# A change to a kernel

A Trainium2 kernel in raw Bass. Each change is traced through the code before it is run; then its result is given, and at the end why.

## The inputs

The reference program's inputs, by name, type and shape:

~~~text
L0_attn_a_x: float32 [8, 512, 128]
L0_attn_a_w_qkv: float32 [384, 128]
L0_attn_a_b_qkv: float32 [384]
L0_attn_a_w_out: float32 [128, 128]
L0_attn_a_b_out: float32 [128]
L0_attn_b_Wq: float32 [128, 128]
L0_attn_b_Wk: float32 [128, 128]
L0_attn_b_Wv: float32 [128, 128]
L0_attn_b_Wo: float32 [128, 128]
L0_ffn_w_gate: int32 [384, 128]
L0_ffn_w_up: int32 [384, 128]
L0_ffn_w_down: int32 [128, 384]
~~~

## The kernel

This version passes the check below. Parts that the changes do not touch are left out, as marked.

~~~python
import math
from contextlib import ExitStack
import concourse.bass as bass
from concourse import mybir
ALU = mybir.AluOpType
ACT = mybir.ActivationFunctionType
F32 = mybir.dt.float32
BF16 = mybir.dt.bfloat16
I32 = mybir.dt.int32
AX_X = mybir.AxisListType.X
P = 128
EPS = 1e-5
NEG = -1e30
QSCALE = 8.0 ** -0.5
CLIP = 1e-8
LOG_CLIP = math.log(CLIP)
DMA = 16
def hybrid_block(nc, x, w_qkv, b_qkv, w_out, b_out, wq_b, wk_b, wv_b, wo_b, w_gate, w_up, w_down, out):
    B, T, D = x.shape
    H, HD = 16, D // 16
    NT = T // P
    FC = w_gate.shape[0] // P
    RATIO = min(8, max(1, T // 64))
    L = T // RATIO
    GPT = P // RATIO
    HH = min(128, int(T * 0.1))
    NK = L + HH
    HPO = H // 2
    assert D == P and T == 512 and NK <= P
    Q_PART = (0, 0, 1, 1, 0, 2)
    K_PART = (0, 1, 0, 1, 2, 0)
    NPAIR = len(Q_PART)
    AL = 4
    A_SC = AL + NPAIR * HD
    A_MX = A_SC + 3
    B_SC = NPAIR * HD
    B_MX = B_SC + 3
    TILES = (((0, 0),), ((1, 0), (3, T - P)), ((2, 0),))
    WIDTH = (T, T, T - 2 * P)
    with ExitStack() as ctx:
        def sb(name, shape, dt=F32):
            return ctx.enter_context(nc.sbuf_tensor(name, shape, dt))
        def sem(name):
            return ctx.enter_context(nc.semaphore(name))
        bank = [ctx.enter_context(nc.psum_tensor(f"bank{i}", [P, 512], F32)) for i in range(8)]
# ... lines 46 to 83 left out
        k_stacks = sb("k_stacks", [P, H, T], BF16)
        qst = [q_stacks[64 * s:64 * s + 64, :, :] for s in range(2)]
        kst = [k_stacks[64 * s:64 * s + 64, :, :] for s in range(2)]
        nm = [sb(f"nm{s}", [P, NT, H]) for s in range(2)]
        qsm = sb("qsm", [64, H, T], BF16)
# ... lines 89 to 91 left out
        vA = sb("vA", [P, NT, H, HD + 1])
        pT = [sb(f"pT{i}", [P, sum(WIDTH)]) for i in range(2)]
        rzo = [sb(f"rzo{s}", [P, HPO, NT]) for s in range(2)]
        o = [sb(f"o{s}", [P, NT, P]) for s in range(2)]
# ... lines 96 to 118 left out
        NE = 8
        E = setup[:, :].rearrange("p (n t) -> p n t", n=NE)
        alibi = sb("alibi", [1, AL + 1, T], BF16)
        junk = sb("junk", [P, T])
        spare = sb("spare", [P, 1])
        nmB = sb("nmB", [P, H, NT])
        Z = sb("Z", [P, H, NT])
        lnZ = sb("lnZ", [P, H, NT])
        thr = sb("thr", [P, H, NT])
        acc = sb("acc", [P, H, NT])
# ... lines 129 to 139 left out
        sel = sb("sel", [P, NT, HH])
        kcat = sb("kcat", [P, NK])
        krest = sb("krest", [P, NK])
        kcp = sb("kcp", [P, 3, NK], BF16)
        kcst = sb("kcst", [64, H, NK], BF16)
        vcat = sb("vcat", [P, H, HD])
        vsm = sb("vsm", [P, H, HD + 1])
        p2 = [sb(f"p2_{i}", [P, T]) for i in range(2)]
        part_dram = [nc.dram_tensor(f"part_dram{s}", [B, P, 2, 3, T], BF16, kind="Internal").ap() for s in range(2)]
        x2_dram = nc.dram_tensor("x2_dram", [B, T, D], F32, kind="Internal").ap()
        nm_dram = [nc.dram_tensor(f"nm_dram{s}", [H, 3, T], BF16, kind="Internal").ap() for s in range(2)]
        kcp_dram = nc.dram_tensor("kcp_dram", [P, 3, NK], BF16, kind="Internal").ap()
# ... lines 152 to 188 left out
        s_mrow = [sem(f"maxima_rows_loaded{s}") for s in range(2)]
        s_s2 = [sem(f"scores_minus_max{s}") for s in range(2)]
        s_p = [sem(f"probabilities{s}") for s in range(2)]
        s_pv = [sem(f"heads_weighted{s}") for s in range(2)]
        s_rzo = [sem(f"sums_inverted{s}") for s in range(2)]
        s_o = [sem(f"heads_normalised{s}") for s in range(2)]
# ... lines 195 to 217 left out
        s_rden = sem("compressed_denominators_inverted")
        s_cat = sem("compressed_in_place")
        s_bs = sem("full_scores")
        s_bm = sem("full_maxima")
        s_be = sem("full_exponentials")
        s_bz = sem("full_log_sums")
        s_bt = sem("clip_thresholds")
        s_bn = sem("entropy_sums")
        s_brz = sem("full_sums_inverted")
        s_bi = sem("influences")
        s_imp = sem("importance_steps")
        s_dg = sem("importance_diagonals")
# ... lines 230 to 237 left out
        PT_AT = {0: 0, 1: T, 3: T + T - P, 2: 2 * T}
        def stack_rows(st_, j, base):
            return st_[base + j * HD:base + (j + 1) * HD, :, :]
        with nc.Block() as block:
            @block.sync
            def _(sp):
# ... lines 244 to 262 left out
                for r in range(AL):
                    sp.dma_start(qst[0][r:r + 1, :, :], q_rows[r].broadcast_to([1, H, T])).then_inc(s_rows, DMA)
                    sp.dma_start(kst[0][r:r + 1, :, :], k_rows[r].broadcast_to([1, H, T])).then_inc(s_rows, DMA)
                for r in range(3):
                    sp.dma_start(kst[0][A_SC + r:A_SC + r + 1, :, :], ones_row).then_inc(s_rows, DMA)
                    sp.dma_start(kcst[B_SC + r:B_SC + r + 1, :, :],
                                 alibi[:, AL:AL + 1, 0:NK].broadcast_to([1, H, NK])).then_inc(s_rows, DMA)
                sp.wait_ge(s_rows, (2 * AL + 6) * DMA)
            @block.gpsimd
# ... lines 272 to 307 left out
            def _(act):
                act.preload_act_table_set("natural_log_exp_and_others")
                for n, dst in enumerate((wqkvT[:, 0:P], wqkvT[:, P:2 * P], wqkvT[:, 2 * P:3 * P], woutT[:, :])):
                    act.wait_ge(s_wtr, n + 1)
                    act.activation(dst, bank[n][:, 0:P], ACT.Copy).then_inc(s_wev, 1)
                for i, w in enumerate((wgT, wuT, wdT)):
                    for c in range(FC):
                        n = 4 + i * FC + c
                        act.wait_ge(s_wtr, n + 1)
                        act.activation(w[:, c, :], bank[n % 8][:, 0:P], ACT.Copy).then_inc(s_wev, 1)
            @block.vector
            def _(dve):
                dve.wait_ge(s_const, 3)
                dve.tensor_copy(iota_f[:, :], iota_i[:, :]).then_inc(s_cdve, 1)
                dve.tensor_copy(alibi[:, 0:AL, :], alibi_i[:, :, :]).then_inc(s_cdve, 1)
                dve.wait_ge(s_w, 14 * DMA)
                dve.tensor_scalar(bqs[:, :], bqk[:, 0:1], QSCALE, None, ALU.mult).then_inc(s_cdve, 1)
                dve.tensor_scalar(wfp[:, :, :], wint[:, :, :], 1.0 / 127.0, None, ALU.mult).then_inc(s_wfp, 1)
            @block.tensor
            def _(pe):
                pe.wait_ge(s_const, 3)
                pe.wait_ge(s_w, 14 * DMA)
                for n in range(4):
                    pe.transpose(bank[n][:, 0:P], wload[:, n, :], identf[:, :]).then_inc(s_wtr, 1)
                pe.wait_ge(s_wfp, 1)
                for i in range(3):
                    for c in range(FC):
                        n = 4 + i * FC + c
                        if n >= 8:
                            pe.wait_ge(s_wev, n - 7)
                        pe.transpose(bank[n % 8][:, 0:P], wfp[:, i, c * P:(c + 1) * P], identf[:, :]).then_inc(s_wtr, 1)
                pe.wait_ge(s_wev, 4 + 3 * FC)
        RING = (bank[0], bank[1], bank[2], bank[6])
        RN = len(RING)
        INFL_AT = HPO * NT * (HD + 1)
        NMAIN = NT * H
        infl_ps = bank[5][:, INFL_AT:INFL_AT + NMAIN]
        A2_AT = 8
        S2_AT = 42
        def a2_tiles(n):
            return [u for u in range(3 * H) if A2_AT + (2 * u) // 3 == n]
        def s1_heads(n):
            return range(2 * n, 2 * n + 2) if n < H // 2 else ()
        def s2_heads(n):
            return range(2 * (n - S2_AT), 2 * (n - S2_AT) + 2) if S2_AT <= n < S2_AT + H // 2 else ()
        CAUSAL = (((3, 0),), ((0, 0), (2, P)), ((1, 0),))
        def one_pass(i, a, p, m, s):
            with nc.Block() as block:
                @block.sync
                def _(sp):
                    if p:
                        sp.dma_start(xs[0][:, :, :],
                                     x[bass.ds(i + 1, 1), :, :].rearrange("a (t p) d -> p (a t) d", p=P)
                                     ).then_inc(s_xin, DMA)
                    if s:
                        for j, pt in enumerate(Q_PART):
                            sp.dma_start(qsm[j * HD:(j + 1) * HD, :, :],
                                         part_dram[1][bass.ds(i - 2, 1), :, 0, pt, :].rearrange(
                                             "a (h d) t -> (a d) h t", d=HD)).then_inc(s_qsm, DMA)
                        sp.dma_start(x2s[:, :, :],
                                     x2_dram[bass.ds(i - 2, 1), :, :].rearrange("a (t p) d -> p (a t) d", p=P)
                                     ).then_inc(s_x2ld, DMA)
                        sp.wait_ge(s_ka, 2)
                        sp.wait_ge(s_kp, 2)
                        sp.dma_start(kcp_dram, kcp[:, :, :]).then_inc(s_kd, DMA)
                        sp.wait_ge(s_kd, DMA)
                        for j, pt in enumerate(K_PART):
                            sp.dma_start(stack_rows(kcst, j, 0),
                                         kcp_dram[:, pt, :].rearrange("(h d) t -> d h t", d=HD)).then_inc(s_kc, DMA)
                    if m:
                        sp.wait_ge(s_hi[1], 4)
                        sp.wait_ge(s_rest[1], 4)
# ... lines 380 to 382 left out
                        sp.wait_ge(s_pd[1], DMA)
                        for k, (stk, parts) in enumerate(((qst[1], Q_PART), (kst[1], K_PART))):
                            for j, pt in enumerate(parts):
                                sp.dma_start(stack_rows(stk, j, 0),
                                             part_dram[1][bass.ds(i - 1, 1), :, k, pt, :].rearrange(
                                                 "a (h d) t -> (a d) h t", d=HD)).then_inc(s_stack[1], DMA)
                    def max_rows(s_, stk, base):
                        sp.wait_ge(s_mp[s_], 2)
                        sp.dma_start(nm_dram[s_], nmp[s_][:, :, :]).then_inc(s_nd[s_], DMA)
                        sp.wait_ge(s_nd[s_], DMA)
                        sp.dma_start(stk[base:base + 3, :, :], nm_dram[s_].rearrange("h r t -> r h t")
                                     ).then_inc(s_mrow[s_], DMA)
                    if a:
                        max_rows(0, qst[0], A_SC)
                    if s:
                        max_rows(1, qsm, B_SC)
                    if a:
                        sp.wait_ge(s_xr[2], 1)
                        sp.dma_start(x2_dram[bass.ds(i, 1), :, :].rearrange("a (t p) d -> p (a t) d", p=P),
                                     xs[2][:, :, :]).then_inc(s_x2st, DMA)
                    if p:
# ... lines 404 to 407 left out
                        if a:
                            sp.wait_ge(s_s2[0], 3 * H)
                        for k, (stk, parts) in enumerate(((qst[0], Q_PART), (kst[0], K_PART))):
                            for j, pt in enumerate(parts):
                                sp.dma_start(stack_rows(stk, j, AL),
# ... lines 413 to 424 left out
                def _(pool):
                    def ln(u):
                        pool.wait_ge(s_mv[u], 1)
                        pool.tensor_tensor(ve[u][:, :], mv[u][:, :, 1], eps[:, :], ALU.add).then_inc(s_ve[u], 1)
                        pool.wait_ge(s_ve[u], 1)
                        pool.tensor_tensor(rstd[u][:, :], ve[u][:, :], neghalf[:, :], ALU.pow).then_inc(s_rs[u], 1)
                    def rests(k):
                        pool.wait_ge(s_hi[k], 1)
                        for c in range(2):
                            if c:
                                pool.wait_ge(s_hi[k], 2)
                            pool.tensor_tensor(rest[k][:, c, :], qf[k][:, c, :], part[k][:, c, 0, :], ALU.subtract
                                               ).then_inc(s_rest[k], 1)
                    def lows(k):
                        for c in range(2):
                            pool.wait_ge(s_hi[k], 3 + c)
                            pool.tensor_tensor(part[k][:, c, 2, :], rest[k][:, c, :], part[k][:, c, 1, :],
                                               ALU.subtract).then_inc(s_rest[k], 1)
                    def max_rest(k):
                        pool.wait_ge(s_ma[k], 2)
                        pool.tensor_tensor(nmr[k][:, :], nmf[k][:, :], nmp[k][:, 0, :], ALU.subtract
                                           ).then_inc(s_mp[k], 1)
                    def max_low(k):
                        pool.wait_ge(s_ma[k], 3)
                        pool.tensor_tensor(nmp[k][:, 2, :], nmr[k][:, :], nmp[k][:, 1, :], ALU.subtract
                                           ).then_inc(s_mp[k], 1)
# ... lines 451 to 455 left out
                    if m:
# ... lines 457 to 459 left out
                        for c in range(2):
                            pool.wait_ge(s_vt[1], c + 1)
                            pool.tensor_tensor(kw[:, c, :, :], ktok[:, c, :, :], ktok[:, c, :, :], ALU.mult
                                               ).then_inc(s_sq, 1)
                    for n in range(NMAIN):
                        if m:
                            h, t = n // NT, n % NT
                            pool.wait_ge(s_bz, n + 1)
                            pool.tensor_tensor(thr[:, h, t:t + 1], lnZ[:, h, t:t + 1], nmB[:, h, t:t + 1],
                                               ALU.subtract).then_inc(s_bt, 1)
                        if a and n == 1:
# ... lines 471 to 495 left out
                def _(act):
                    def ln(u, ps):
                        act.wait_ge(s_xt[u], 1)
                        act.activation(xnT[u // 2][:, :], ps[:, :], ACT.Copy).then_inc(s_xe[u], 1)
                    def qk(k, c, ps):
                        act.wait_ge(s_proj[k], c + 1)
                        if k == 0 and c == 0 and m:
                            act.wait_ge(s_rest[1], 4)
                        if k == 0:
                            act.activation(qf[k][:, c, :], ps[:, :], ACT.Identity,
                                           bias=bqk[:, 1:2] if c else bqs[:, 0:1],
                                           scale=1.0 if c else QSCALE).then_inc(s_qf[k], 1)
                        else:
                            act.activation(qf[k][:, c, :], ps[:, :], ACT.Copy, scale=1.0 if c else QSCALE
                                           ).then_inc(s_qf[k], 1)
                    def high(k, c):
                        act.wait_ge(s_qf[k], c + 1)
                        if k == 0 and c == 0 and m:
                            act.wait_ge(s_pd[1], DMA)
                        act.activation(part[k][:, c, 0, :], qf[k][:, c, :], ACT.Copy).then_inc(s_hi[k], 1)
                    def mid(k, c):
                        act.wait_ge(s_rest[k], c + 1)
                        act.activation(part[k][:, c, 1, :], rest[k][:, c, :], ACT.Copy).then_inc(s_hi[k], 1)
                    def max_high(k):
                        act.wait_ge(s_mt[k], 1)
                        act.activation(nmf[k][:, :], bank[7][0:H, :], ACT.Copy).then_inc(s_ma[k], 1)
                        act.wait_ge(s_ma[k], 1)
                        act.activation(nmp[k][:, 0, :], nmf[k][:, :], ACT.Copy).then_inc(s_ma[k], 1)
                    def max_mid(k):
                        act.wait_ge(s_mp[k], 1)
                        act.activation(nmp[k][:, 1, :], nmr[k][:, :], ACT.Copy).then_inc(s_ma[k], 1)
                    def out_t(k, ps):
                        act.wait_ge(s_ot[k], 1)
                        act.activation(oT[k][:, :], ps[:, :], ACT.Copy).then_inc(s_oe[k], 1)
                    def gate(k, c, ps):
                        act.wait_ge(s_g[k], c + 1)
                        act.activation(gated[:, k, c, :], ps[:, :], ACT.Copy).then_inc(s_gc[k], 1)
                    def silu(k):
                        act.wait_ge(s_gc[k], FC)
                        act.activation(gated[:, k, :, :], gated[:, k, :, :], ACT.Silu).then_inc(s_sil[k], 1)
                        act.preload_act_table_set("natural_log_exp_and_others")
                    if s:
                        act.activation(kcp[:, 0, :], kcat[:, :], ACT.Copy).then_inc(s_ka, 1)
                        act.activation(vsm[0:NK, :, 0:HD], vcat[0:NK, :, :], ACT.Copy).then_inc(s_vs, 1)
                        act.wait_ge(s_kp, 1)
                        act.activation(kcp[:, 1, :], krest[:, :], ACT.Copy).then_inc(s_ka, 1)
                    if m:
                        ln(2, bank[6])
                        qk(1, 0, bank[6])
                        qk(1, 1, bank[6])
                        high(1, 0)
                        high(1, 1)
                        act.wait_ge(s_proj[1], 3)
                        act.activation(ktok[:, 0, :, :].rearrange("p t d -> p (t d)"), bank[6][:, :], ACT.Copy
                                       ).then_inc(s_vt[1], 1)
                        mid(1, 0)
                        act.wait_ge(s_proj[1], 4)
                        act.activation(ktok[:, 1, :, :].rearrange("p t d -> p (t d)"), bank[6][:, :], ACT.Copy
                                       ).then_inc(s_vt[1], 1)
                        mid(1, 1)
                        act.wait_ge(s_n2, 2)
                        act.activation(nln[:, :, :, :], ncl[:, :, :, :], ACT.Ln).then_inc(s_root, 1)
                        act.wait_ge(s_root, 1)
                        act.activation(nroot[:, :, :, :], nln[:, :, :, :], ACT.Exp, scale=0.5).then_inc(s_root, 1)
                        for c in range(2):
                            act.wait_ge(s_nnm, c + 1)
                            act.activation(ew[:, c, :], bank[6][0:H, :], ACT.Exp, bias=nnm[:, c:c + 1],
                                           accum_out=zw[:, c:c + 1]).then_inc(s_ew, 1)
                        for c in range(2):
                            act.wait_ge(s_ew, c + 1)
                            act.wait_ge(s_rzw, c + 1)
                            act.activation(ew[:, c, :], ew[:, c, :], ACT.Copy, scale=rzw[:, c:c + 1]
                                           ).then_inc(s_wn, 1)
                        act.wait_ge(s_wt, 1)
                        act.activation(wt[:, :, :, :].rearrange("p i t h -> p (i t h)"), bank[6][:, 0:2 * NT * H],
                                       ACT.Copy).then_inc(s_wte, 1)
                        act.wait_ge(s_wte, 1)
                        act.activation(wrep[:, :, :].rearrange("p t (h d) -> p (t h) d", d=HD),
                                       wt[:, 0, :, :].rearrange("p t (h a) -> p (t h) a", a=1).broadcast_to(
                                           [P, NT * H, HD]), ACT.Copy).then_inc(s_wrep, 1)
                    for n in range(NMAIN):
                        if m:
                            h, t = n // NT, n % NT
                            act.wait_ge(s_bm, n + 1)
                            if n >= NE:
                                act.wait_ge(s_bn, n - NE + 1)
                                act.wait_ge(s_bi, h - 1)
                            act.activation(E[:, n % NE, :], RING[n % RN][:, :], ACT.Exp, bias=nmB[:, h, t:t + 1],
                                           accum_out=Z[:, h, t:t + 1]).then_inc(s_be, 1)
                            act.wait_ge(s_be, n + 1)
                            act.activation(lnZ[:, h, t:t + 1], Z[:, h, t:t + 1], ACT.Ln, scale=CLIP
                                           ).then_inc(s_bz, 1)
                        if a:
                            if n == 0:
                                max_high(0)
                            if n == 1:
                                max_mid(0)
                            for u in a2_tiles(n):
                                h, c = u // 3, u % 3
                                if h >= 2:
                                    act.wait_ge(s_pv[0], h - 1)
                                act.wait_ge(s_s2[0], u + 1)
                                act.activation(pT[h % 2][:, c * T:c * T + WIDTH[c]], bank[3 + u % 2][:, 0:WIDTH[c]],
                                               ACT.Exp).then_inc(s_p[0], 1)
                        if s:
                            if n == 9:
                                max_high(1)
                            if n == 10:
                                max_mid(1)
                            for h in s2_heads(n):
                                if h >= 2:
                                    act.wait_ge(s_pv[1], h - 1)
                                act.wait_ge(s_s2[1], h + 1)
                                act.activation(p2[h % 2][0:NK, :], bank[3 + h % 2][0:NK, :], ACT.Exp
                                               ).then_inc(s_p[1], 1)
                        if a:
                            if n == 42:
                                out_t(0, bank[7])
                            if n == 47:
                                ln(1, bank[7])
                            if 48 <= n < 48 + FC:
                                gate(0, n - 48, bank[7])
                            if n == 48 + FC:
                                silu(0)
                        if s:
                            if n == 52:
                                out_t(1, bank[3])
                            if n == 56:
                                ln(3, bank[3])
                            if 57 <= n < 57 + FC:
                                gate(1, n - 57, bank[3])
                            if n == 57 + FC:
                                silu(1)
                        if p:
                            if n == 57:
                                ln(0, bank[7])
                            if n == 58:
                                qk(0, 0, bank[7])
                            if n == 59:
                                qk(0, 1, bank[7])
                                high(0, 0)
                            if n == 60:
                                high(0, 1)
                            if n == 61:
                                mid(0, 0)
                            if n == 62:
                                mid(0, 1)
                @block.vector
                def _(dve):
                    def stats(u):
                        for t in range(NT):
                            last = dve.bn_stats(st[u][:, t, :], (xs[0], xs[1], xs[2], xs[3])[u][:, t, :])
                        last.then_inc(s_st[u], 1)
                        dve.wait_ge(s_st[u], 1)
                        for t in range(NT):
                            last = dve.bn_aggr(mv[u][:, t, :], st[u][:, t, :])
                        last.then_inc(s_mv[u], 1)
                    def normalise(u):
                        dve.wait_ge(s_rs[u], 1)
                        if u == 0 and a:
                            dve.wait_ge(s_xt[1], 1)
                        if u == 3 and m:
                            dve.wait_ge(s_xt[2], 1)
                        for t in range(NT):
                            last = dve.tensor_scalar(xn[u // 2][:, t, :], xs[u][:, t, :], mv[u][:, t, 0:1],
                                                     rstd[u][:, t:t + 1], ALU.subtract, ALU.mult)
                        last.then_inc(s_xn[u], 1)
                    def causal_maxima(h):
                        for c, parts in enumerate(CAUSAL):
                            u = 3 * h + c
                            dve.wait_ge(s_s1[0], u + 1)
                            for t, at in parts:
                                last = dve.tensor_reduce(nm[0][:, t, h:h + 1],
                                                         bank[3 + u % 2][:, at:at + (t + 1) * P], AX_X, ALU.max,
                                                         negate=True)
                            last.then_inc(s_m1[0], 1)
                    def norm_heads(k, half):
                        dve.wait_ge(s_pv[k], (half + 1) * HPO)
                        ps = bank[5][:, 0:INFL_AT].rearrange("p (h t e) -> p h t e", h=HPO, t=NT)
                        dve.reciprocal(rzo[k][:, :, :], ps[:, :, :, HD]).then_inc(s_rzo[k], 1)
                        dve.wait_ge(s_rzo[k], half + 1)
                        for t in range(NT):
                            last = dve.tensor_tensor(
                                o[k][:, t, half * HPO * HD:(half + 1) * HPO * HD].rearrange("p (h d) -> p h d", d=HD),
                                ps[:, :, t, 0:HD], rzo[k][:, :, t:t + 1].broadcast_to([P, HPO, HD]), ALU.mult)
                        last.then_inc(s_o[k], 1)
                    def residual(u, ps, written, before):
                        dve.wait_ge(written, 1)
                        dve.tensor_tensor(xs[u][:, :, :].rearrange("p t d -> p (t d)"), ps[:, :],
                                          before[:, :, :].rearrange("p t d -> p (t d)"), ALU.add
                                          ).then_inc(s_xr[u], 1)
                    def hidden(k, c, ps):
                        dve.wait_ge(s_g[k], FC + c + 1)
                        dve.wait_ge(s_sil[k], 1)
                        dve.tensor_tensor(gated[:, k, c, :], ps[:, :], gated[:, k, c, :], ALU.mult
                                          ).then_inc(s_hid[k], 1)
                    def entropy(n):
                        h, t = n // NT, n % NT
                        if n:
                            dve.wait_ge(s_bn, n)
                        dve.wait_ge(s_bt, n + 1)
                        dve.scalar_tensor_tensor(out=junk[:, :], in0=RING[n % RN][:, :], scalar=thr[:, h, t:t + 1],
                                                 in1=E[:, n % NE, :], op0=ALU.max, op1=ALU.mult,
                                                 accum_out=acc[:, h, t:t + 1]).then_inc(s_bn, 1)
                        if t == NT - 1:
                            dve.reciprocal(rz[:, h, :], Z[:, h, :]).then_inc(s_brz, 1)
# ... lines 702 to 745 left out
                    if m:
# ... lines 747 to 754 left out
                        if s:
                            dve.wait_ge(s_kp, 1)
                            dve.wait_ge(s_vs, 1)
                        dve.tensor_tensor(kcat[:, 0:L], bank[6][:, 0:L], rden[:, :], ALU.mult).then_inc(s_cat, 1)
                        dve.tensor_tensor(vcat[0:L, :, :],
                                          bank[6][0:L, 2 * P:3 * P].rearrange("p (h d) -> p h d", d=HD),
                                          vrden[:, :].rearrange("p (h a) -> p h a", a=1).broadcast_to([L, H, HD]),
                                          ALU.mult).then_inc(s_cat, 1)
                    for n in range(NMAIN):
                        if m:
                            h, t = n // NT, n % NT
                            dve.wait_ge(s_bs, n + 1)
                            dve.tensor_reduce(nmB[:, h, t:t + 1], RING[n % RN][:, :], AX_X, ALU.max, negate=True
                                              ).then_inc(s_bm, 1)
                            if n >= 2:
                                entropy(n - 2)
                        if s:
                            for h in s1_heads(n):
                                dve.wait_ge(s_s1[1], h + 1)
                                dve.tensor_reduce(nm[1][:, :, h], bank[3 + h % 2][:, 0:NT * NK].rearrange(
                                    "p (t k) -> p t k", t=NT), AX_X, ALU.max, negate=True).then_inc(s_m1[1], 1)
                        if a:
# ... lines 777 to 807 left out
                        if p:
# ... lines 809 to 813 left out
                            if n == 60:
                                dve.wait_ge(s_proj[0], 3)
                                if a:
                                    dve.wait_ge(s_pv[0], H)
                                for t in range(NT):
                                    last = dve.tensor_tensor(
# ... lines 820 to 823 left out
                    if m:
                        entropy(NMAIN - 2)
                        entropy(NMAIN - 1)
                        dve.wait_ge(s_bn, NMAIN)
                        dve.wait_ge(s_brz, H)
                        dve.tensor_tensor(t1[:, :, :], acc[:, :, :], rz[:, :, :], ALU.mult).then_inc(s_imp, 1)
# ... lines 830 to 836 left out
                        dve.tensor_reduce(own[:, :], t3[:, :, :].rearrange("p h t -> p t h"), AX_X, ALU.add
                                          ).then_inc(s_imp, 1)
                        dve.wait_ge(s_bi, H)
                        dve.tensor_reduce(infl[:, :], infl_ps.rearrange("p (h t) -> p t h", t=NT), AX_X, ALU.add
                                          ).then_inc(s_imp, 1)
# ... lines 842 to 849 left out
                    if m:
                        dve.wait_ge(s_rb, 1)
                        for t in range(NT):
                            dve.tensor_scalar(E[:, t, 0:T - t * P], bank[6][:, t * P:T], imp[:, t:t + 1], None,
                                              ALU.is_gt, ALU.add, accum_out=cnt[:, 0, t:t + 1])
                            dve.scalar_tensor_tensor(out=E[:, 4, t * P:(t + 1) * P],
                                                     in0=bank[6][:, t * P:(t + 1) * P], scalar=imp[:, t:t + 1],
                                                     in1=tri[:, :], op0=ALU.is_equal, op1=ALU.mult,
                                                     accum_out=cnt[:, 1, t:t + 1])
                            if t:
                                last = dve.tensor_scalar(E[:, 4 + t, 0:t * P], bank[6][:, 0:t * P],
                                                         imp[:, t:t + 1], None, ALU.is_ge, ALU.add,
                                                         accum_out=cnt[:, 2, t:t + 1])
                            else:
                                dve.memset(cnt[:, 2, 0:1], 0.0)
# ... lines 865 to 874 left out
                        dve.wait_ge(s_gat, 1)
                        dve.tensor_copy(kcat[:, L:NK], bank[6][:, 0:HH])
                        dve.tensor_copy(vcat[L:NK, :, :], bank[6][L:NK, P:2 * P].rearrange("p (h d) -> p h d", d=HD))
                @block.tensor
                def _(pe):
                    def ln(u, ps):
                        pe.wait_ge(s_xn[u], 1)
                        for t in range(NT):
                            last = pe.transpose(ps[:, t * P:(t + 1) * P], xn[u // 2][:, t, :], identf[:, :])
                        last.then_inc(s_xt[u], 1)
                    def channels_by(w, k, u, ps):
                        pe.matmul(ps[:, :], w, xnT[u // 2][:, :], start=True, stop=True).then_inc(s_proj[k], 1)
                    def tokens_by(w, k, u, ps):
                        for t in range(NT):
                            last = pe.matmul(ps[:, t * P:(t + 1) * P], xnT[u // 2][:, t * P:(t + 1) * P], w,
                                             start=True, stop=True)
                        last.then_inc(s_proj[k], 1)
                    def causal_scores(h):
                        for c, parts in enumerate(CAUSAL):
                            u = 3 * h + c
                            if u >= 2:
                                pe.wait_ge(s_m1[0], u - 1)
                            for t, at in parts:
                                pe.matmul(bank[3 + u % 2][:, at:at + (t + 1) * P],
                                          qst[0][0:A_SC, h, t * P:(t + 1) * P], kst[0][0:A_SC, h, 0:(t + 1) * P],
                                          start=True, stop=True)
                                last = pe.matmul(bank[3 + u % 2][:, at + t * P:at + (t + 1) * P], identb[:, :],
                                                 maskqk[:, :], start=False, stop=True, skip_group_check=True)
                            last.then_inc(s_s1[0], 1)
                    def transpose_max(k):
                        for t in range(NT):
                            last = pe.transpose(bank[7][0:H, t * P:(t + 1) * P], nm[k][:, t, :], identf[:, :])
                        last.then_inc(s_mt[k], 1)
                    def causal_minus_max(u):
                        h, parts = u // 3, TILES[u % 3]
                        if u >= 2:
                            pe.wait_ge(s_p[0], u - 1)
                        elif s:
                            pe.wait_ge(s_m1[1], H)
                        for k, at in parts:
                            w = T - k * P
                            pe.matmul(bank[3 + u % 2][:, at:at + w], kst[0][0:A_MX, h, k * P:(k + 1) * P],
                                      qst[0][0:A_MX, h, k * P:T], start=True, stop=True)
                            last = pe.matmul(bank[3 + u % 2][:, at:at + P], identb[:, :], maskkq[:, :],
                                             start=False, stop=True, skip_group_check=True)
                        last.then_inc(s_s2[0], 1)
                    def weigh(h):
                        pe.wait_ge(s_p[0], 3 * h + 3)
                        if h == HPO:
                            pe.wait_ge(s_o[0], 1)
                        for t in range(NT):
                            c = ((h % HPO) * NT + t) * (HD + 1)
                            for k in range(t + 1):
                                at = PT_AT[k] + (t - k) * P
                                last = pe.matmul(bank[5][:, c:c + HD + 1], pT[h % 2][:, at:at + P], vA[:, k, h, :],
                                                 start=(k == 0), stop=(k == t))
                        last.then_inc(s_pv[0], 1)
                    def weigh_hh(h):
                        pe.wait_ge(s_p[1], h + 1)
                        if h == 0 and a:
                            pe.wait_ge(s_o[0], 2)
                        if h == HPO:
                            pe.wait_ge(s_o[1], 1)
                        for t in range(NT):
                            c = ((h % HPO) * NT + t) * (HD + 1)
                            last = pe.matmul(bank[5][:, c:c + HD + 1], p2[h % 2][0:NK, t * P:(t + 1) * P],
                                             vsm[0:NK, h, :], start=True, stop=True)
                        last.then_inc(s_pv[1], 1)
                    def influence(h, tiles, n):
                        pe.wait_ge(s_brz, h + 1)
                        if a and n > 25:
                            pe.wait_ge(s_o[0], 2 if n > 40 else 1)
                        if s and n > 46:
                            pe.wait_ge(s_o[1], 2 if n > 49 else 1)
                        for k in tiles:
                            for t in range(NT):
                                last = pe.matmul(infl_ps[:, h * NT + k:h * NT + k + 1],
                                                 E[:, (h * NT + t) % NE, k * P:(k + 1) * P], rz[:, h, t:t + 1],
                                                 start=(t == 0), stop=(t == NT - 1))
                        if tiles[-1] == NT - 1:
                            last.then_inc(s_bi, 1)
                    def transpose_out(k, ps):
                        pe.wait_ge(s_o[k], 2)
                        for t in range(NT):
                            last = pe.transpose(ps[:, t * P:(t + 1) * P], o[k][:, t, :], identf[:, :])
                        last.then_inc(s_ot[k], 1)
                    def project_out(k, w, ps):
                        pe.wait_ge(s_oe[k], 1)
                        for t in range(NT):
                            last = pe.matmul(ps[:, t * P:(t + 1) * P], oT[k][:, t * P:(t + 1) * P], w,
                                             start=True, stop=True)
                        last.then_inc(s_op[k], 1)
                    def gate(k, c, ps):
                        if c:
                            pe.wait_ge(s_gc[k], c)
                        else:
                            pe.wait_ge(s_xe[2 * k + 1], 1)
                        pe.matmul(ps[:, :], wgT[:, c, :], xnT[k][:, :], start=True, stop=True).then_inc(s_g[k], 1)
                    def up(k, c, ps):
                        if c:
                            pe.wait_ge(s_hid[k], c)
                        else:
                            pe.wait_ge(s_gc[k], FC)
                        pe.matmul(ps[:, :], wuT[:, c, :], xnT[k][:, :], start=True, stop=True).then_inc(s_g[k], 1)
                    def down(k, ps):
                        pe.wait_ge(s_hid[k], FC)
                        for t in range(NT):
                            for c in range(FC):
                                last = pe.matmul(ps[:, t * P:(t + 1) * P], gated[:, k, c, t * P:(t + 1) * P],
                                                 wdT[:, c, :], start=(c == 0), stop=(c == FC - 1))
                        last.then_inc(s_dn[k], 1)
                    for h in range(H):
                        if a:
                            causal_scores(h)
                        if not m:
                            continue
                        if h == 0:
# ... lines 992 to 1005 left out
                                pe.wait_ge(s_ew, 1)
                            else:
                                pe.wait_ge(s_vt[1], 2)
                                pe.wait_ge(s_nrm, 1)
                            for t in range(NT):
                                last = pe.transpose(bank[6][0:H, t * P:(t + 1) * P], nrm[:, c, t, :], identf[:, :])
                            last.then_inc(s_nt, 1)
                        if h == 13:
                            pe.wait_ge(s_ew, 2)
                            pe.wait_ge(s_wn, 2)
                            for c in range(2):
                                for t in range(NT):
                                    at = (c * NT + t) * H
                                    last = pe.matmul(bank[6][:, at:at + H], ew[:, c, t * P:(t + 1) * P],
                                                     identf[0:H, 0:H], start=True, stop=True)
                            last.then_inc(s_wt, 1)
                        if h == 15:
                            pe.wait_ge(s_wte, 1)
                            pe.wait_ge(s_kw, 1)
                            pe.wait_ge(s_wrep, 1)
                            for t in range(NT):
                                own_g = group[:, t, t * GPT:(t + 1) * GPT]
                                pe.matmul(bank[6][:, t * GPT:(t + 1) * GPT], kw[:, 0, t, :], own_g, start=True,
                                          stop=True)
                                pe.matmul(bank[6][:, L + t * GPT:L + (t + 1) * GPT], wrep[:, t, :], own_g,
                                          start=True, stop=True)
                            for t in range(NT):
                                pe.matmul(bank[6][0:L, 2 * P:3 * P], group[:, t, :], kw[:, 1, t, :], start=(t == 0),
                                          stop=(t == NT - 1))
                            for t in range(NT):
                                last = pe.matmul(bank[6][0:L, 3 * P:3 * P + H], group[:, t, :], wt[:, 1, t, :],
                                                 start=(t == 0), stop=(t == NT - 1))
                            last.then_inc(s_cmp, 1)
                    if m:
                        pe.wait_ge(s_stack[1], 2 * NPAIR * DMA)
                    for n in range(NMAIN):
                        if m:
                            h, t = n // NT, n % NT
                            if n >= RN:
                                pe.wait_ge(s_bn, n - RN + 1)
                            elif RING[n] is bank[6]:
                                pe.wait_ge(s_cat, 2)
                            pe.matmul(RING[n % RN][:, :], qst[1][0:B_SC, h, t * P:(t + 1) * P],
                                      kst[1][0:B_SC, h, :], start=True, stop=True).then_inc(s_bs, 1)
                            if h and t >= 2:
                                influence(h - 1, (0, 1) if t == 2 else (2, 3), n)
                        if a and n == 0:
                            pe.wait_ge(s_m1[0], 3 * H)
                            transpose_max(0)
                        if s:
                            for h in s1_heads(n):
                                if h >= 2:
                                    pe.wait_ge(s_m1[1], h - 1)
                                else:
                                    pe.wait_ge(s_kc, NPAIR * DMA)
                                    pe.wait_ge(s_qsm, NPAIR * DMA)
                                    if a:
                                        pe.wait_ge(s_m1[0], 3 * H)
                                for t in range(NT):
                                    last = pe.matmul(bank[3 + h % 2][:, t * NK:(t + 1) * NK],
                                                     qsm[0:B_SC, h, t * P:(t + 1) * P], kcst[0:B_SC, h, :],
                                                     start=True, stop=True)
                                last.then_inc(s_s1[1], 1)
                            if n == 9:
                                pe.wait_ge(s_m1[1], H)
                                if a:
                                    pe.wait_ge(s_ma[0], 1)
                                transpose_max(1)
                        if a:
                            if n == A2_AT:
                                pe.wait_ge(s_mrow[0], DMA)
                            for u in a2_tiles(n):
                                causal_minus_max(u)
                                if u % 3 == 2 and u > 2:
                                    weigh(u // 3 - 1)
                            if n == 40:
                                weigh(H - 1)
                        if s:
                            if n == S2_AT:
                                pe.wait_ge(s_mrow[1], DMA)
                                if a:
                                    pe.wait_ge(s_p[0], 3 * H)
                            for h in s2_heads(n):
                                if h >= 2:
                                    pe.wait_ge(s_p[1], h - 1)
                                pe.matmul(bank[3 + h % 2][0:NK, :], kcst[0:B_MX, h, :], qsm[0:B_MX, h, :],
                                          start=True, stop=True).then_inc(s_s2[1], 1)
                                if h:
                                    weigh_hh(h - 1)
# ... lines 1095 to 1140 left out
                    if m:
                        influence(H - 1, (0, 1, 2, 3), NMAIN)
                    if s:
                        down(1, bank[3])
                    if m:
# ... lines 1146 to 1154 left out
                        for t in range(NT):
                            last = pe.matmul(bank[6][L:NK, P:2 * P], sel[:, t, :], ktok[:, 1, t, :], start=(t == 0),
                                             stop=(t == NT - 1))
                        last.then_inc(s_gat, 1)
# ... lines 1159 to 1168 left out
_INS = ['L0_attn_a_x', 'L0_attn_a_w_qkv', 'L0_attn_a_b_qkv', 'L0_attn_a_w_out', 'L0_attn_a_b_out',
        'L0_attn_b_Wq', 'L0_attn_b_Wk', 'L0_attn_b_Wv', 'L0_attn_b_Wo',
        'L0_ffn_w_gate', 'L0_ffn_w_up', 'L0_ffn_w_down']
_OUTS = [((8, 512, 128), 'float32')]
def kernel(**inputs):
# ... lines 1174 to 1179 left out
    for name in _INS:
        a = _np.ascontiguousarray(inputs[name])
        arrays[f"in_{name}_dram"] = a
        args.append(nc.dram_tensor(f"in_{name}_dram", a.shape, _mybir.dt.from_np(a.dtype), kind="ExternalInput").ap())
    for i, (shape, dtype) in enumerate(_OUTS):
        dt = _mybir.dt.from_np(_np.dtype(dtype))
        args.append(nc.dram_tensor(f"out_{i}_dram", shape, dt, kind="ExternalOutput").ap())
# ... lines 1187 to 1191 left out
~~~

## The check

Each version is built for the chip and then run in the instruction-level simulator with its race detector on. The run must end, and the outputs must be finite and agree with the reference within bounds. A version can fail by a data race, a semaphore race, a deadlock, NaN or inf, wrong values, a read of memory that it has not written, or a refusal by the build. The simulator fills memory that was never written with NaN and refuses most reads of bytes that still belong to an earlier tile.

## Change 1, to the kernel above

~~~diff
--- before.py
+++ after.py
@@ -341,6 +341,7 @@
         RN = len(RING)
         INFL_AT = HPO * NT * (HD + 1)
         NMAIN = NT * H
+        LEAD = 1
         infl_ps = bank[5][:, INFL_AT:INFL_AT + NMAIN]
         A2_AT = 8
         S2_AT = 42
@@ -574,17 +575,6 @@
                                        wt[:, 0, :, :].rearrange("p t (h a) -> p (t h) a", a=1).broadcast_to(
                                            [P, NT * H, HD]), ACT.Copy).then_inc(s_wrep, 1)
                     for n in range(NMAIN):
-                        if m:
-                            h, t = n // NT, n % NT
-                            act.wait_ge(s_bm, n + 1)
-                            if n >= NE:
-                                act.wait_ge(s_bn, n - NE + 1)
-                                act.wait_ge(s_bi, h - 1)
-                            act.activation(E[:, n % NE, :], RING[n % RN][:, :], ACT.Exp, bias=nmB[:, h, t:t + 1],
-                                           accum_out=Z[:, h, t:t + 1]).then_inc(s_be, 1)
-                            act.wait_ge(s_be, n + 1)
-                            act.activation(lnZ[:, h, t:t + 1], Z[:, h, t:t + 1], ACT.Ln, scale=CLIP
-                                           ).then_inc(s_bz, 1)
                         if a:
                             if n == 0:
                                 max_high(0)
@@ -608,6 +598,17 @@
                                 act.wait_ge(s_s2[1], h + 1)
                                 act.activation(p2[h % 2][0:NK, :], bank[3 + h % 2][0:NK, :], ACT.Exp
                                                ).then_inc(s_p[1], 1)
+                        if m:
+                            h, t = n // NT, n % NT
+                            act.wait_ge(s_bm, n + 1)
+                            if n >= NE:
+                                act.wait_ge(s_bn, n - NE + 1)
+                                act.wait_ge(s_bi, h - 1)
+                            act.activation(E[:, n % NE, :], RING[n % RN][:, :], ACT.Exp, bias=nmB[:, h, t:t + 1],
+                                           accum_out=Z[:, h, t:t + 1]).then_inc(s_be, 1)
+                            act.wait_ge(s_be, n + 1)
+                            act.activation(lnZ[:, h, t:t + 1], Z[:, h, t:t + 1], ACT.Ln, scale=CLIP
+                                           ).then_inc(s_bz, 1)
                         if a:
                             if n == 42:
                                 out_t(0, bank[7])
@@ -953,6 +954,14 @@
                                                  start=(t == 0), stop=(t == NT - 1))
                         if tiles[-1] == NT - 1:
                             last.then_inc(s_bi, 1)
+                    def full_scores(n):
+                        h, t = n // NT, n % NT
+                        if n >= RN:
+                            pe.wait_ge(s_bn, n - RN + 1)
+                        elif RING[n] is bank[6]:
+                            pe.wait_ge(s_cat, 2)
+                        pe.matmul(RING[n % RN][:, :], qst[1][0:B_SC, h, t * P:(t + 1) * P],
+                                  kst[1][0:B_SC, h, :], start=True, stop=True).then_inc(s_bs, 1)
                     def transpose_out(k, ps):
                         pe.wait_ge(s_o[k], 2)
                         for t in range(NT):
@@ -1038,15 +1047,13 @@
                             last.then_inc(s_cmp, 1)
                     if m:
                         pe.wait_ge(s_stack[1], 2 * NPAIR * DMA)
+                        for n in range(LEAD):
+                            full_scores(n)
                     for n in range(NMAIN):
                         if m:
+                            if n + LEAD < NMAIN:
+                                full_scores(n + LEAD)
                             h, t = n // NT, n % NT
-                            if n >= RN:
-                                pe.wait_ge(s_bn, n - RN + 1)
-                            elif RING[n] is bank[6]:
-                                pe.wait_ge(s_cat, 2)
-                            pe.matmul(RING[n % RN][:, :], qst[1][0:B_SC, h, t * P:(t + 1) * P],
-                                      kst[1][0:B_SC, h, :], start=True, stop=True).then_inc(s_bs, 1)
                             if h and t >= 2:
                                 influence(h - 1, (0, 1) if t == 2 else (2, 3), n)
                         if a and n == 0:
~~~

### Trace

1. The diff, in order.
 - New constant `LEAD = 1`; touches nothing by itself.
 - ACT loop: the `if m` group (Exp of RING[n % 4] into E[n % 8], with Z; then Ln into lnZ; waits s_bm, s_bn, s_bi, s_be; increments s_be, s_bz) leaves the top of trip n.
 - ACT loop: the same group returns after the `a` group (max_high(0), max_mid(0), a2 tiles) and the `s` group (max_high(1), max_mid(1), s2 heads).
 - PE: new helper `full_scores(n)`, with the same matmul, s_bn/s_cat waits and s_bs increment.
 - PE loop: trip 0's scores are issued before the loop; trip n issues full_scores(n + 1) before influence.

2. Scores indices. Prologue: n=0. Trips 0..62 issue 1..63; trip 63 has `n + LEAD < NMAIN` false. All 64 are issued once and in order, so s_bs still counts n+1 for tile n. Inside the helper h and t come from its own n; the loop recomputes `h, t = n // NT, n % NT` before influence. The operands are those of the old matmul. Indices close.

3. Is a ring bank overwritten early? Tile 4 (trip 3) goes to bank[0] and waits `s_bn >= 1`: entropy(0), the last reader of tile 0. Exp(0) precedes entropy(0) through s_bz, thr and s_bt, and the maximum precedes Exp through s_bm. Tile 30 waits s_bn >= 27, and tile 26 is its bank's previous user; entropy(26) makes 27. Tile 63 waits 60, entropy(59). Each tile from tile 3 on carries its own wait, so issuing one trip sooner removes no guard. Tile 3 is bank[6]: `elif RING[n] is bank[6]: pe.wait_ge(s_cat, 2)` now runs in trip 2, and DVE raises s_cat before its loop. The bank side closes.

4. Does the lead deadlock PE against DVE? Trip n of PE waits s_bn >= n-2 for tile n+1, that is entropy(n-3), run in DVE trip n-1 after reduce(n-1). That reduce needs tile n-1, issued in PE trip n-2. Entropy(n-3) needs Exp(n-3), from ACT trip n-3. Influence in trip 6 (h=2-1=0) needs s_brz >= 1: entropy(3) in DVE trip 5, needing tile 5, issued in PE trip 4. Trip 26 may also wait s_o[0] for weigh(7), issued at u=26, n=8+52//3=25; tile 27, now ahead of that influence, needs only entropy(23) in DVE trip 25. No cycle appears on this side.

5. E slots. Exp(8) writes slot 0 and waits s_bn >= 1 and s_bi >= 1 (h=2). Influence(0) finishes in PE trip 7, before which stands tile 8, waiting s_bn >= 5, entropy(4). Neither needs Exp(8). At n=63, h=15, s_bi >= 14 comes from PE trip 59. The guards moved with the Exp, so reuse of E stays ordered.

6. The ACT move against the a2 tiles. ACT trip n waits s_s2[0] u+1 from PE trip n, behind tile n+1 and perhaps influence. Tile n+1 needs Exp(n-3), and influence at n=4h+2 needs entropy(4h-1), hence Exp(n-3); both are in earlier ACT trips. causal_minus_max(u) waits s_p[0] >= u-1, an earlier tile. weigh at u=3g+2 waits s_p[0] >= 3g, also earlier. The first trip, n=8, holds u=0 and u=1 (2//3=0); it waits for the maxima rows through s_mrow[0], so that chain has to be complete by then without Exp(8).

7. The s2 heads, n=42..49: PE trip 46 issues head 8, weigh_hh(7), head 9, weigh_hh(8). The ACT Exps of heads 8 and 9 need s_s2[1] 9 and 10; weigh_hh(7) needs s_p[1] 8, raised by head 7 in trip 45. None needs Exp(46). This part closes.

8. The maxima chain under the move. ACT trip 0: `max_high(0)` waits `s_mt[0] >= 1`. PE trip 0 gives it after tile 1 and the transposes, which need s_m1[0] = 48 from work before the loop. It then raises s_ma[0] to 2, and Exp(0) and Ln(0) follow, s_bz = 1. No cycle in trip 0.

9. ACT trip 1: `max_mid(0)` starts with `act.wait_ge(s_mp[k], 1)`. Only Pool's max_rest raises s_mp[0] from 0, since max_low waits s_ma 3, which max_mid itself makes. Question: can Pool reach max_rest(0) while ACT stands there? Pool's loop opens trip n with `pool.wait_ge(s_bz, n + 1)`, and `if a and n == 1:` stands after it. In trip 1 that wait is s_bz >= 2, raised by Ln(1). Ln(1) now stands behind max_mid(0) on ACT. The old order had Ln(1) before max_mid(0), so Pool was released first. The Trainium skill's PSUM page gives Pool and ACT in-order queues, so neither passes its blocked wait.

10. Which call sits under `n == 1` is left out (lines 471 on). The printed condition matches ACT's `if n == 1: max_mid(0)`, and max_rest can start once max_high(0) of trip 0 has raised s_ma[0] to 2. If max_rest(0) is there, the circle is: max_mid(0) waits s_mp[0] 1, Pool waits s_bz 2, Ln(1) waits behind max_mid(0). Only a max_rest(0) placed in Pool's trip 0 below this branch, or before the loop, would avoid it.

11. The same shape for `s`: ACT trip 10 runs max_mid(1) before Ln(10). If Pool's max_rest(1) stands in its trip 10, it waits s_bz >= 11, and that circle closes too. Its Pool trip is not printed; trip 9 would escape. The later ACT groups (out_t, ln, gate, silu, qk, high, mid) still follow Ln(n), so they are not affected.

12. Forecast: the PE lead is well guarded, and no unordered access or uninitialised read was found. The danger is the ACT move: it puts a wait on Pool's max_rest ahead of the Ln that releases Pool's trip 1. The cycle would be met on every schedule in the first pass with both `a` and `m`, at ACT trip 1. The call's place is partly left out, but the printed branch points to it, so a hang is expected.

Verdict before the run: it deadlocks (chance of passing: 12 in 100).

### Result

The version deadlocked.

~~~text
DeadlockException: Deadlock detected!
simulate(): machine quiescent with 68 timeline(s) still parked — deadlock:
  core 0 I-1364: parked on SemWait { wait: SyncWait { sync_type: semaphore, id: 173, ant_name: Some("maxima_pool_steps0"), wait_mode: sem_ge_imm, wait_value: Some(2), wait_reg: None }, receive_overhead_ns: 0 }
  core 0 I-1409: parked on SemWait { wait: SyncWait { sync_type: semaphore, id: 222, ant_name: Some("full_log_sums"), wait_mode: sem_ge_imm, wait_value: Some(2), wait_reg: None }, receive_overhead_ns: 35 }
  core 0 I-1607: parked on SemWait { wait: SyncWait { sync_type: semaphore, id: 173, ant_name: Some("maxima_pool_steps0"), wait_mode: sem_ge_imm, wait_value: Some(1), wait_reg: None }, receive_overhead_ns: 8 }
[cut]
~~~

## Trying a fix

Step 9, with step 10, found this circle: I-1607 is `max_mid(0)` awaiting `maxima_pool_steps0` 1, I-1409 is Pool awaiting `full_log_sums` 2, and I-1364 is `max_rows(0)` awaiting 2. Both maxima chains, step 11's included, must follow Ln(n); the head Exps may stay ahead. The list is cut.

~~~diff
--- before.py
+++ after.py
@@ -577,8 +577,4 @@
                     for n in range(NMAIN):
                         if a:
-                            if n == 0:
-                                max_high(0)
-                            if n == 1:
-                                max_mid(0)
                             for u in a2_tiles(n):
                                 h, c = u // 3, u % 3
@@ -589,8 +585,4 @@
                                                ACT.Exp).then_inc(s_p[0], 1)
                         if s:
-                            if n == 9:
-                                max_high(1)
-                            if n == 10:
-                                max_mid(1)
                             for h in s2_heads(n):
                                 if h >= 2:
@@ -611,4 +603,8 @@
                                            ).then_inc(s_bz, 1)
                         if a:
+                            if n == 0:
+                                max_high(0)
+                            if n == 1:
+                                max_mid(0)
                             if n == 42:
                                 out_t(0, bank[7])
@@ -620,4 +616,8 @@
                                 silu(0)
                         if s:
+                            if n == 9:
+                                max_high(1)
+                            if n == 10:
+                                max_mid(1)
                             if n == 52:
                                 out_t(1, bank[3])
~~~

Ln(1) now precedes `max_mid(0)`, so Pool's wait for 2 is met; Ln(10) likewise precedes `max_mid(1)`. No count changes. The tile Exps still precede Exp(8), so the maxima rows must arrive without Ln(8). That holds if Pool's `max_low(0)` stands in trip 7 or earlier, which is likely but not printed. Left-out PE and DVE calls could also meet the one-tile lead badly. Both risks look small. Chance of passing: 88 in 100.

The patched version passed the check.

The pass confirms that Ln(1) ahead of `max_mid(0)` cures the fault, and it bears out the one-tile lead; the patched version was not run on a chip. "Both maxima chains … must follow Ln(n)" says too much: `max_high` waits for PE's `s_mt[k]`, so its move was not needed. The `max_mid(1)` hunk guessed at left-out Pool lines and no run tested it alone. Given up is the chains' place ahead of the Exp.

## Why change 1 failed

The rule comes from the code's waits and the PSUM page of the Trainium skill, which makes the ScalarE and GpSimdE queues strict FIFO: a wait on another engine may not stand ahead of an increment that the other engine needs, directly or through further engines, in order to answer. Before the change, Ln(1) stood ahead of `max_mid(0)`. A chip would hang too, since the hang-debugging page names unsatisfiable semaphore waits as a cause; not run there.

The trace in hindsight. The forecast was right, and step 9 decided it. Step 4 has one false piece: "Influence in trip 6 (h=2-1=0)". Trip 6 has h = 6 // 4 = 1, so the head is 1 - 1 = 0; the wait of s_brz at 1 that follows is right. Step 10 inferred the place of max_rest(0), which is left out; the message settles that it is not ahead of Pool's parked wait, since s_mp[0] never reached 1. Step 11's second cycle also rests on left-out lines and was never run; the patched version puts Ln(10) ahead of max_mid(1) again, which removes that order.

To carry over. When a producer is moved below other work in the same engine's loop, list each wait it now stands behind, and check whether the engine that must satisfy that wait first needs, directly or through other engines, an increment of the moved producer that now comes after the wait.
